# A change to a kernel

A Trainium2 kernel in raw Bass. Each change is traced through the code before it is run; then its result is given, and at the end why.

## The inputs

From the reference program:

~~~python
kernel_name = 'mk_adaln_attn_ffn_d1_seqx_r8_84e520'
~~~

The reference program's inputs, by name, type and shape:

~~~text
x: float32 [32, 32, 512]
itok_B_78_3631: int32 [32]
itok_Bx16_0_63: int32 [32, 16]
itok_B_207_1644: int32 [32]
L0_cond_log_dt: float32 [32]
L0_cond_C: float32 [32, 64, 2]
L0_cond_log_A_real: float32 [32, 64]
L0_cond_A_imag: float32 [32, 64]
L0_cond_D: float32 [32]
L0_attn_w_qkv: float32 [6144, 512]
L0_attn_w_dense: float32 [512, 4096]
L0_cond2_Wq: float32 [4096, 512]
L0_cond2_Wk: float32 [1024, 512]
L0_cond2_Wv: float32 [1024, 512]
L0_cond2_Wo: float32 [512, 4096]
L0_cond2_q_norm_w: float32 [128]
L0_cond2_k_norm_w: float32 [128]
L0_cond2_k_cache: float32 [64, 32, 8, 128]
L0_cond2_v_cache: float32 [64, 32, 8, 128]
L0_ffn_lora_A: float32 [8, 16, 512]
L0_ffn_lora_B: float32 [8, 512, 16]
L0_ffn_W: float32 [512, 512]
L0_ffn_bias: float32 [512]
L0_ffn_lora_weights: float32 [8]
~~~

## The kernel

This version passes the check below. Parts that the changes do not touch are left out, as marked.

~~~python
from contextlib import ExitStack
import numpy as np
import concourse.bass as bass
from concourse import mybir
F32 = mybir.dt.float32
F32R = mybir.dt.float32r
I32 = mybir.dt.int32
ALU = mybir.AluOpType
ACT = mybir.ActivationFunctionType
X = mybir.AxisListType.X
P = 128
B, S, E = 32, 32, 512
TOK = B * S
EC = E // P
TT = TOK // P
HALF = TOK // 2
HQ, HK, D = 32, 8, 128
G = HQ // HK
N_MODES = 64
PAGES, PSIZE, NPP = 64, 32, 16
CACHE = NPP * PSIZE
RUN = 2
GATHERS = CACHE // (P * RUN)
KEYS = CACHE + S
RUN_KEYS = KEYS // RUN
# ... lines 26 to 59 left out
C_COLS = C_RUNPOS + 1
# ... lines 61 to 85 left out
        self.eng, self.sem, self.n = eng, sem, 0
# ... lines 87 to 111 left out
class Weights:
    def __init__(self, ctx, nc):
        self.raw = ctx.enter_context(nc.sbuf_tensor("w_raw", [P, 2, EC, 5 * D], F32))
        self.hi = ctx.enter_context(nc.sbuf_tensor("w_hi", [P, 2, EC, 5 * D], F32R))
        self.lo = ctx.enter_context(nc.sbuf_tensor("w_lo", [P, 2, EC, 5 * D], F32R))
# ... lines 117 to 121 left out
def ssm_conv(nc, io, cst, x_res, y_hi, y_lo, weights, space):
    with ExitStack() as ctx:
        sb = lambda name, shape, dt=F32: ctx.enter_context(nc.sbuf_tensor(name, shape, dt))
        ps = lambda name, shape: ctx.enter_context(nc.psum_tensor(name, shape, F32))
        sem = lambda name: ctx.enter_context(nc.semaphore(name))
# ... lines 127 to 191 left out
        def _(sp):
            sp.dma_start(modes[:, :, :].rearrange("p i h -> p (i h)"), io["modes"]).then_inc(modes_in, 16)
            sp.dma_start(cst[:, :], io["cst"]).then_inc(cst_in, 16)
# ... lines 195 to 200 left out
            sp.dma_start(x_res[:, :, :], io["xT"].rearrange("(c p) n -> p c n", p=P)).then_inc(x_in, 16)
            w_qkv = io["w_qkv_t"].rearrange("(c p) n -> p c n", p=P)
            for n in range(2):
                at = (HQ + HK) * D + n * E
                sp.dma_start(weights.raw[:, n, :, 0:E], w_qkv[:, :, at:at + E]).then_inc(v_weights_in, 16)
# ... lines 206 to 244 left out
        def _(act):
            act.wait_ge(cst_in, 16)
            act.wait_ge(decay_ready, 1)
            for h in range(S):
                ins = nc.scalar.activation(mag[:, h, :], lstep, ACT.Exp, scale=d_re[:, h:h + 1])
                if h % HG == HG - 1:
                    ins.then_inc(mag_ready, 1)
            act.wait_ge(step_angles_ready, 1)
            nc.scalar.activation(step_ang[:, :, :], step_ang[:, :, :], ACT.Sin).then_inc(step_sines_ready, 1)
            def take_kernel(g):
                act.wait_ge(kern_done, g + 1)
                nc.scalar.activation(group(kern, g).rearrange("i h j -> i (h j)"), p_kern[:, g, 0:HG * J_STEPS],
                                     ACT.Copy).then_inc(kern_taken, 1)
# ... lines 258 to 262 left out
            for q in range(S // 4):
                act.wait_ge(y_ready, q + 1)
                nc.scalar.activation(four_heads(y_hi[:, :, :], q), four_heads(y_flat, q), ACT.Copy).then_inc(hi_ready, 1)
                if q < EC:
                    for n, c in v_pieces(q):
                        nc.scalar.activation(weights.hi[:, n, c, 0:E], weights.raw[:, n, c, 0:E], ACT.Copy).then_inc(v_weights_hi, 1)
        @block.vector
        def _(v):
# ... lines 271 to 284 left out
            reduce_angle(step, v, step_ang[:, :, :], step_turns[:, :, :],
                         bc(cst[:, C_SHIFT + NA:C_SHIFT + ANG], 2, [P, 2, S]))
            v.engine_nop().then_inc(step_angles_ready, 1)
            def angles(g):
                step(v.tensor_tensor(group(ang, g), bc(d_im[:, g * HG:(g + 1) * HG], 2, [P, HG, NA]),
                                     bc(lstep, 1, [P, HG, NA]), ALU.mult))
                reduce_angle(step, v, group(ang, g), turns[:, :, :], bc(cst[:, C_SHIFT:C_SHIFT + NA], 1, [P, HG, NA]))
# ... lines 292 to 313 left out
            re_row, im_row = cst[:, C_RE:C_RE + 1], cst[:, C_IM:C_IM + 1]
# ... lines 315 to 321 left out
            def finish(g):
                hs = slice(g * HG, (g + 1) * HG)
# ... lines 324 to 334 left out
            def split_low(q):
                v.wait_ge(hi_ready, q + 1)
                v.tensor_tensor(four_heads(y_lo[:, :, :], q), four_heads(y_flat, q), four_heads(y_hi[:, :, :], q).bitcast(F32),
# ... lines 338 to 342 left out
            for c in range(EC):
                step(v.tensor_scalar(keep[:, c, :], len_f[:, :], cst[:, C_LPOS + c:C_LPOS + c + 1], None, ALU.is_gt))
# ... lines 345 to 350 left out
            for q in range(1, S // 4):
                mask_outputs(q)
                split_low(q - 1)
                if q <= EC:
                    for n, c in v_pieces(q - 1):
                        v.wait_ge(v_weights_hi, n * EC + c + 1)
                        v.tensor_tensor(weights.lo[:, n, c, 0:E], weights.raw[:, n, c, 0:E],
                                        weights.hi[:, n, c, 0:E].bitcast(F32), ALU.subtract).then_inc(v_weights_lo, 1)
# ... lines 359 to 382 left out
                    convolve(s)
                    if s == KERNELS_AFTER.get(g + 2):
                        kernels(g + 2)
def three_pass(pe, out, a_hi, a_lo, b_hi, b_lo, start, stop):
    pe.matmul(out, a_hi, b_hi, start=start, stop=False)
    pe.matmul(out, a_hi, b_lo, start=False, stop=False)
    return pe.matmul(out, a_lo, b_hi, start=False, stop=stop)
def gqa(nc, io, cst, x_res, y_hi, y_lo, weights, tables):
    with ExitStack() as ctx:
        sb = lambda name, shape, dt=F32: ctx.enter_context(nc.sbuf_tensor(name, shape, dt))
        sem = lambda name: ctx.enter_context(nc.semaphore(name))
        w_raw, w_hi, w_lo = weights.raw[:, 0], weights.hi[:, 0], weights.lo[:, 0]
        wd_raw, wd_hi, wd_lo = (a[:, 1, :, 0:E] for a in (weights.raw, weights.hi, weights.lo))
        q_t = sb("q_t", [P, B, G, S])
# ... lines 397 to 400 left out
        v_out = sb("v_out", [P, 2, E])
        probs = sb("probs", [P, 2, B // 2, S])
        probs_t = sb("probs_t", [P, 2, 4, P])
        top = sb("top", [P, 2, B // 2])
        total = sb("total", [P, 2, B // 2])
        p_proj = ctx.enter_context(nc.psum_tensor("p_proj", [P, 2, E], F32))
        p_score = ctx.enter_context(nc.psum_tensor("p_score", [P, 2, 4, P], F32))
        p_val = ctx.enter_context(nc.psum_tensor("p_val", [P, 4, 4, P], F32))
        causal = cst[:, C_CAUSAL:C_CAUSAL + S]
        w_in = sem("w_in")
        w_hi_ready = sem("w_hi_ready")
        w_lo_ready = sem("w_lo_ready")
        wd_in = sem("wd_in")
# ... lines 414 to 421 left out
        x_lo_ready = sem("x_lo_ready")
# ... lines 423 to 430 left out
        unfolded = sem("unfolded")
# ... lines 432 to 447 left out
        second = lambda k: isinstance(k, int) and k == 1
# ... lines 449 to 451 left out
        def _(sp):
# ... lines 453 to 455 left out
            for t in range(VT):
                sp.wait_ge(proj_taken, t + 1)
                sp.dma_start(v_rows[:, t % TT, t // TT * E:(t // TT + 1) * E], v_out[:, t % 2, :]).then_inc(v_stored[t % 2], 16)
            for i in range(2):
                sp.wait_ge(v_stored[i], 16 * VT // 2)
            def body(k, first, last):
# ... lines 462 to 466 left out
                if last:
                    sp.wait_ge(w_lo_ready, EC * HK)
                    sp.dma_start(weights.raw[:, 0, :, 0:E], w_next[:, :, 0:E]).then_inc(w_next_in, 16)
                    sp.wait_ge(wd_lo_ready, G * HK)
                    sp.dma_start(weights.raw[:, 1, :, 0:E], w_next[:, :, E:2 * E]).then_inc(w_next_in, 16)
                else:
                    sp.wait_ge(w_lo_ready, EC * (k + 1))
# ... lines 474 to 477 left out
            tables.load_tables(sp, io)
# ... lines 479 to 481 left out
        def _(act):
            def split_w(k):
                act.wait_ge(w_in, 32 * k + 32)
                act.wait_ge(proj_done, TT if isinstance(k, int) and k == 0 else k * QT + VT)
                nc.scalar.activation(w_hi[:, :, :], w_raw[:, :, :], ACT.Copy).then_inc(w_hi_ready, 1)
            def split_next():
                act.wait_ge(w_next_in, 16)
                act.wait_ge(proj_done, VT + HK * QT)
                nc.scalar.activation(w_hi[:, :, 0:E], w_raw[:, :, 0:E], ACT.Copy).then_inc(w_hi_ready, 1)
            for t in range(VT):
# ... lines 492 to 496 left out
                nc.scalar.activation(v_out[:, t % 2, :], p_proj[:, t % 2, :], ACT.Copy).then_inc(proj_taken, 1)
# ... lines 498 to 500 left out
            def split_values(k, hf):
                act.wait_ge(val_done, 2 * k + hf + 1)
                for j in range(4):
                    nc.scalar.activation(pick(o_hi, hf, j), p_val[:, j, :, :].rearrange("p bg (g s) -> p bg g s", s=S),
                                         ACT.Copy).then_inc(o_hi_ready, 1)
            def split_wd(k):
                act.wait_ge(wd_in, 16 * k + 16)
                if isinstance(k, int) and k == 0:
# ... lines 509 to 511 left out
                for c in range(G):
                    nc.scalar.activation(wd_hi[:, c, :], wd_raw[:, c, :], ACT.Copy).then_inc(wd_hi_ready, 1)
            def body(k, first, last):
                for i in range(QT):
                    act.wait_ge(proj_done, k * QT + VT + i + 1)
                    hf, head = i // (G + 1), i % (G + 1)
                    if head < G:
                        to = q_t[:, hf * B // 2:(hf + 1) * B // 2, head, :]
                    else:
                        to = k_t[:, hf * HALF:(hf + 1) * HALF].rearrange("p (b s) -> p b s", s=S)
                    nc.scalar.activation(to, p_proj[:, i % 2, :].rearrange("p (b s) -> p b s", s=S), ACT.Copy).then_inc(proj_taken, 1)
# ... lines 523 to 543 left out
            for i in range(OT):
                act.wait_ge(out_added, (HK - 1) * OT + i + 3)
                at = slice(i // EC * HALF, (i // EC + 1) * HALF)
                nc.scalar.activation(y_hi[:, i % EC, at], x_res[:, i % EC, at], ACT.Copy).then_inc(x_hi_ready, 1)
        @block.vector
        def _(v):
            flat = lambda a: a.rearrange("p a b -> p (a b)")
            def centre(k, hf):
                n = 2 * k + hf + 1
                v.wait_ge(scores_done, n)
                v.transpose(out=flat(probs[:, hf, :, :]), in_=flat(p_score[:, hf, :, :])).then_inc(unfolded, 1)
                v.wait_ge(unfolded, n)
# ... lines 556 to 575 left out
            def add_out(k, i):
                v.wait_ge(out_done, k * OT + i + 1)
                at = x_res[:, i % EC, i // EC * HALF:(i // EC + 1) * HALF]
                v.tensor_tensor(at, at, p_proj[:, i % 2, :], ALU.add).then_inc(out_added, 1)
# ... lines 580 to 584 left out
            def split_w(k, c):
                cols = slice(0, 5 * D if not isinstance(k, int) or k < HK else E)
                if c == 0:
                    v.wait_ge(w_hi_ready, k + 1)
                v.tensor_tensor(w_lo[:, c, cols], w_raw[:, c, cols], w_hi[:, c, cols].bitcast(F32), ALU.subtract).then_inc(w_lo_ready, 1)
# ... lines 590 to 630 left out
            def split_x(i):
                v.wait_ge(x_hi_ready, i + 1)
                at = slice(i // EC * HALF, (i // EC + 1) * HALF)
                v.tensor_tensor(y_lo[:, i % EC, at], x_res[:, i % EC, at], y_hi[:, i % EC, at].bitcast(F32), ALU.subtract).then_inc(x_lo_ready, 1)
# ... lines 635 to 640 left out
        def _(pe):
            for t in range(VT):
                if t >= 2:
                    pe.wait_ge(proj_taken, t - 1)
                for c in range(EC):
                    at = slice(t % TT * P, (t % TT + 1) * P)
                    last_mm = three_pass(pe, p_proj[:, t % 2, :], y_hi[:, c, at], y_lo[:, c, at],
                                         weights.hi[:, t // TT, c, 0:E], weights.lo[:, t // TT, c, 0:E],
                                         c == 0, c == EC - 1)
                last_mm.then_inc(proj_done, 1)
            def product_tile(k, i, between=lambda: None, final=False):
# ... lines 652 to 658 left out
                to = slice(i % EC * P, (i % EC + 1) * P)
                at = slice(i // EC * HALF, (i // EC + 1) * HALF)
                for g in range(G):
                    if i == 0:
                        pe.wait_ge(wd_lo_ready, G * k + g + 1)
                    last_mm = three_pass(pe, p_proj[:, i % 2, :], wd_hi[:, g, to], wd_lo[:, g, to],
                                         o_hi[:, g, at], o_lo[:, g, at], g == 0, g == G - 1)
                last_mm.then_inc(out_done, 1)
            def scores(k, hf, first):
                if not first:
                    pe.wait_ge(unfolded, 2 * k + hf - 1)
                for bg in range(4):
                    for j in range(4):
                        b = hf * B // 2 + 4 * bg + j
                        mm = pe.matmul(p_score[j * S:(j + 1) * S, hf, bg, :], k_t[:, b * S:(b + 1) * S],
                                       q_t[:, b, :, :].rearrange("p g s -> p (g s)"), start=True, stop=True)
                mm.then_inc(scores_done, 1)
            def values(k, hf, first):
# ... lines 677 to 681 left out
                for n in range(B // 2):
                    bg, j = n // 4, n % 4
                    rows = slice(S * j, S * j + S)
                    mm = pe.matmul(p_val[:, j, bg, :], v_nat[rows, hf * 4 + bg, :], probs_t[rows, hf, bg, :],
                                   start=True, stop=True)
                mm.then_inc(val_done, 1)
            def body(k, first, last):
                for i in range(QT):
                    hf, head = i // (G + 1), i % (G + 1)
# ... lines 691 to 697 left out
                    at = slice(hf * HALF, (hf + 1) * HALF)
                    m = slice(head * D, (head + 1) * D)
                    for c in range(EC):
                        if i == 0:
                            pe.wait_ge(w_lo_ready, EC * k + c + 1)
                        last_mm = three_pass(pe, p_proj[:, i % 2, :], w_hi[:, c, m], w_lo[:, c, m],
                                             y_hi[:, c, at], y_lo[:, c, at], c == 0, c == EC - 1)
                    last_mm.then_inc(proj_done, 1)
# ... lines 706 to 711 left out
                    product_tile(k - 1, i, (lambda: scores(k, 1, first)) if i == 1 else (lambda: None))
                    if i % EC == EC - 1:
                        values(k, i // EC, first)
# ... lines 715 to 725 stand in the diff
        self.pages = sb("pages", [P, B * NPP], I32)
        self.pages_f = sb("pages_f", [P, B * NPP])
        self.len_i = sb("len4_i", [P, B], I32)
        self.len_f = sb("len4_f", [P, B])
        self.rows = sb("rows", [P, B, GATHERS], I32)
# ... lines 731 to 734 left out
        self.norm_w = sb("norm_w", [P, 2, D])
        sem = lambda name: ctx.enter_context(nc.semaphore(name))
        self.table_in = sem("table_in")
# ... lines 738 to 743 stand in the diff
        self.kq_in_0 = sem("kq_in0")
    def page_numbers(self, nc, b):
        return nc.values_load_multi_w_load_instructions(self.pages[0:1, bass.ds(b * NPP, NPP)], engines=(mybir.EngineType.SP,),
# ... lines 747 to 764 left out
    def make_rows(self, v, cst):
# ... lines 766 to 771 left out
        pages = self.pages_f[:, :].rearrange("p (b n) -> p b n", b=B)
        v.tensor_tensor(pages, pages, bc(cst[:, C_RUNPAGE:C_RUNPAGE + NPP], 1, [P, B, NPP]), ALU.mult).then_inc(self.pages_ready, 1)
        v.wait_ge(self.pages_ready, 3)
        v.tensor_reduce(self.rows_f[:, :, :], self.pages_f[:, :].rearrange("p (b g n) -> p b g n", b=B, g=GATHERS), X, ALU.add).then_inc(self.pages_ready, 1)
        v.wait_ge(self.pages_ready, 4)
        v.tensor_scalar(self.rows[:, :, :], self.rows_f[:, :, :], float(PSIZE // RUN), cst[:, C_RUNPOS:C_RUNPOS + 1],
                        ALU.mult, ALU.add).then_inc(self.rows_ready, 1)
def cached_qkv(nc, io, cst, x_res, x_hi, x_lo, weights, tables):
    with ExitStack() as ctx:
        sb = lambda name, shape, dt=F32: ctx.enter_context(nc.sbuf_tensor(name, shape, dt))
        sem = lambda name: ctx.enter_context(nc.semaphore(name))
        w_raw, w_hi, w_lo = (a[:, :, :, 0:E] for a in (weights.raw, weights.hi, weights.lo))
        len_i, norm_w = tables.own_len, tables.norm_w
        pos = sb("pos", [P, TT])
        quarter = sb("quarter", [P, 2])
# ... lines 787 to 791 left out
        eps = sb("eps", [P, 1])
        inv_rms = sb("inv_rms", [P, 4, 4])
        squared = sb("squared", [P, 4, D])
        part_a = sb("part_a", [P, 4, 4, D])
# ... lines 796 to 803 stand in the diff
        w_in = [sem(f"w3_in{i}") for i in range(2)]
        step_s = sem("rot_step")
        angles3 = sem("angles3")
# ... lines 807 to 813 stand in the diff
        rms_ready = sem("rms_ready")
        inv_ready = sem("inv_ready")
        rotated = sem("rotated")
        turned = sem("turned3")
        staged = sem("staged")
        stored = tables.qk_stored
# ... lines 820 to 828 left out
        def _(sp):
            def load_w(n, slot, col):
                if not (isinstance(n, int) and n == 2):
                    sp.wait_ge(lo_piece, (n - 2) * EC)
                sp.dma_start(w_raw[:, slot, :, :], w_all[:, :, bass.ds(col, E)]).then_inc(w_in[slot], 16)
            for t in range(PAIR):
                if t % TT == 4:
                    load_w(t // TT + 2, t // TT, (t // TT + 2) * E)
                sp.wait_ge(tile_taken, t + 1)
                sp.dma_start(v_rows[:, t % TT, t // TT * E:(t // TT + 1) * E], v_out[:, t % 2, :]).then_inc(v_stored[t % 2], 16)
                if t % 2 == 1 and t < TT:
                    c = t // 2
                    sp.dma_start(io["x_mid"].rearrange("(c p) n -> p c n", p=P)[:, c, :], x_res[:, c, :]).then_inc(x_kept, 16)
            def body(m, first, last):
                cols = [sp.snap((2 * m + 2 + i) * E) for i in range(2)]
                to = [sp.snap((2 * m - 2 + i) * P) for i in range(2)]
                for i in range(PAIR):
# ... lines 846 to 851 left out
                    if last and i == TT + 3:
                        sp.wait_ge(x_kept, 16 * EC)
                        sp.wait_ge(stored[0], 16 * ((m - 1) * PAIR // 4 + TT // 4 + 1))
                        tables.load_new(sp, 0, x_res[:, 0, :], tables.keys_0, tables.kq_in_0, qk)
            body(1, True, False)
            _loop(sp, 2, PAIRS - 1, lambda m: body(m, False, False))
            sp.wait_ge(tables.pages_ready, 1)
            tables.load_keys(sp, tables.page_numbers(nc, 0), range(NPP), tables.keys_0, tables.kq_in_0, io["k_pages"])
# ... lines 860 to 863 left out
        def _(act):
            for t in range(PAIR):
                if t == TT:
                    act.wait_ge(angles3, 1)
                    nc.scalar.activation(ang[:, :, :, :], ang[:, :, :, :], ACT.Sin).then_inc(sines3, 1)
                act.wait_ge(tile_done, t + 1)
                if t >= 2:
                    act.wait_ge(v_stored[t % 2], 16 * (t // 2))
                nc.scalar.activation(v_out[:, t % 2, :], p_tile[:, t % 4, :], ACT.Copy).then_inc(tile_taken, 1)
            def split_hi(n, slot, c):
                if c == 0:
                    act.wait_ge(w_in[slot], 8 * (n - slot))
                    act.wait_ge(tile_done, (n - 1) * TT)
                nc.scalar.activation(w_hi[:, slot, c, :], w_raw[:, slot, c, :], ACT.Copy).then_inc(hi_piece, 1)
            def put(m, i):
                u = (m - 1) * PAIR + i
                act.wait_ge(turned, u + 1)
                if not (isinstance(u, int) and u < 4):
                    act.wait_ge(stored[i % 4], 4 * (u - i % 4))
                elif u == 0:
                    act.wait_ge(x_kept, 16 * EC)
                nc.scalar.activation(stage[:, i % 4, :, :, :].rearrange("p b h s -> p h b s"),
                                     p_turn[:, i % 2, :, :].rearrange("p h (b s) -> p h b s", s=S), ACT.Copy).then_inc(staged, 1)
            def body(m, first, last):
                for i in range(PAIR):
                    act.wait_ge(tile_done, m * PAIR + i + 1)
                    for h in range(4):
                        ins = nc.scalar.activation(squared[:, h, :], p_tile[:, i % 4, h * D:(h + 1) * D], ACT.Square,
                                                   accum_out=squares[:, i % 4, h:h + 1])
                    ins.then_inc(squares_ready, 1)
                    act.wait_ge(squares_ready, (m - 1) * PAIR + i + 1)
                    nc.scalar.activation(rms[:, i % 4, :], squares[:, i % 4, :], ACT.Sqrt, bias=eps[:, :], scale=1.0 / D).then_inc(rms_ready, 1)
                    if i >= LAG:
                        put(m, i - LAG)
                    elif not first:
# ... lines 899 to 905 left out
        def _(pool):
            def split_lo(n, slot, c):
                pool.wait_ge(hi_piece, (n - 1) * EC + c + 1)
                nc.gpsimd.tensor_tensor(w_lo[:, slot, c, :], w_raw[:, slot, c, :], w_hi[:, slot, c, :].bitcast(F32),
# ... lines 910 to 913 left out
            def rotate(m, i):
                pool.wait_ge(tile_taken, m * PAIR + i + 1)
# ... lines 916 to 927 left out
            pool.wait_ge(tables.rows_ready, 1)
            nc.gpsimd.tensor_copy(tables.rows_now[:, 0, :], tables.rows[:, 0, :]).then_inc(tables.rows_placed, 1)
            pool.wait_ge(tables.rows_placed, 1)
# ... lines 931 to 933 left out
        def _(v):
            step = Chain(v, step_s)
            def split_hi(n, slot, c):
                if c == 0 and n == 2:
                    v.wait_ge(w_in[slot], 16)
                    v.wait_ge(tile_done, TT)
                v.tensor_copy(w_hi[:, slot, c, :], w_raw[:, slot, c, :]).then_inc(hi_piece, 1)
            for c in range(EC):
                split_hi(1, 1, c)
            tables.make_rows(v, cst)
            v.wait_ge(len_in, 16 * 6)
            step(v.tensor_copy(pos[:, :], len_i[:, :]))
            step(v.tensor_scalar(pos[:, :], pos[:, :], cst[:, C_SPOS:C_SPOS + 1], None, ALU.add))
# ... lines 947 to 949 left out
            for f in range(2):
                step(v.tensor_tensor(ang[:, f, :, :], bc(pos[:, :], 2, [P, TT, D // 2]),
                                     bc(cst[:, C_INVF:C_INVF + D // 2], 1, [P, TT, D // 2]), ALU.mult))
# ... lines 953 to 957 left out
            for which in range(2):
                for f in range(2):
                    for hf in range(2):
                        at = slice(hf * D // 2, (hf + 1) * D // 2)
                        w = bc(norm_w[:, which, at], 1, [P, TT, D // 2])
                        step(v.tensor_tensor(rot[:, which, f, :, at], ang[:, f, :, :], w, ALU.mult))
                step(v.tensor_scalar(rot[:, which, 1, :, D // 2:D], rot[:, which, 1, :, D // 2:D], -1.0, None, ALU.mult))
            def scale_and_rotate(m, i, key):
                u = (m - 1) * PAIR + i
                halves = lambda a: a.rearrange("p (f d) -> p f d", f=2)
                v.wait_ge(rms_ready, u + 1)
                v.reciprocal(inv_rms[:, i % 4, :], rms[:, i % 4, :]).then_inc(inv_ready, 1)
                v.wait_ge(inv_ready, u + 1)
                if not (isinstance(u, int) and u < 4):
                    v.wait_ge(turned, u - 3)
                for h in range(4):
                    inv = inv_rms[:, i % 4, h:h + 1]
                    head = p_tile[:, i % 4, h * D:(h + 1) * D]
                    v.scalar_tensor_tensor(out=part_a[:, i % 4, h, :], in0=head, scalar=inv, in1=rot[:, key, 0, i % TT, :],
                                           op0=ALU.mult, op1=ALU.mult)
                    ins = v.scalar_tensor_tensor(out=halves(part_b[:, i % 4, h, :])[:, ::-1, :], in0=halves(head), scalar=inv,
                                                 in1=halves(rot[:, key, 1, i % TT, :]), op0=ALU.mult, op1=ALU.mult)
                ins.then_inc(tile_taken, 1)
            def tiles(m, key):
# ... lines 982 to 985 left out
            tiles(1, 1)
            _loop(v, 2, PAIRS, lambda m: tiles(m, 0))
        @block.tensor
# ... lines 989 to 994 stand in the diff
                    pe.wait_ge(tile_taken, t - 3)
                rows = slice(i % TT * P, (i % TT + 1) * P)
                for c in range(EC):
                    mm = three_pass(pe, p_tile[:, i % 4, :], x_hi[:, c, rows], x_lo[:, c, rows],
                                    w_hi[:, i // TT, c, :], w_lo[:, i // TT, c, :], c == 0, c == EC - 1)
                mm.then_inc(tile_done, 1)
            def turn(m, i):
                u = (m - 1) * PAIR + i
                pe.wait_ge(rotated, u + 1)
                if not (isinstance(u, int) and u < 2):
                    pe.wait_ge(staged, u - 1)
                for h in range(4):
                    mm = pe.transpose(p_turn[:, i % 2, h, :], part_a[:, i % 4, h, :], ident)
                mm.then_inc(turned, 1)
# ... lines 1009 to 1021 left out
class OutputWeights:
    def __init__(self, ctx, nc):
        self.raw = ctx.enter_context(nc.sbuf_tensor("wo_raw", [P, 2, G, E], F32))
        self.hi = ctx.enter_context(nc.sbuf_tensor("wo_hi", [P, 2, G, E], F32R))
        self.lo = ctx.enter_context(nc.sbuf_tensor("wo_lo", [P, 2, G, E], F32R))
        self.out_stored = [ctx.enter_context(nc.semaphore(f"out_stored{i}")) for i in range(2)]
        self.head_0 = ctx.enter_context(nc.sbuf_tensor("o_head_0", [P, B, G * S], F32))
        self.p_val = ctx.enter_context(nc.psum_tensor("p4_val", [P, 4, E], F32))
# ... lines 1030 to 1035 left out
    def split_first(self, v, g):
        at = slice(g * S, (g + 1) * S)
        raw = self.head_0[:, 0:B // 2, at]
        v.tensor_copy(self.first_hi[:, :, at], raw).then_inc(self.first_hi_ready, 1)
        v.wait_ge(self.first_hi_ready, g + 1)
        v.tensor_tensor(self.first_lo[:, :, at], raw, self.first_hi[:, :, at].bitcast(F32), ALU.subtract).then_inc(self.first_lo_ready, 1)
    def take_values(self, nc, act, outs, slot, after):
        act.wait_ge(self.new_done, after + 1)
        nc.scalar.activation(outs[:, slot, :].rearrange("p (f h n) -> p f h n", f=2, h=4),
                             self.p_val[:, :, 0:2 * P].rearrange("p h (f n) -> p f h n", f=2), ACT.Copy).then_inc(self.out_ready, 1)
# ... lines 1046 to 1048 left out
def cached_attention(nc, io, cst, x_res, wo, tables):
    with ExitStack() as ctx:
        sb = lambda name, shape, dt=F32: ctx.enter_context(nc.sbuf_tensor(name, shape, dt))
        sem = lambda name: ctx.enter_context(nc.semaphore(name))
        NEW = 4
        keys = (tables.keys_0, sb("keys_1", [P, NPP + 1, HK, S]))
        vals = sb("vals", [P, 2, GATHERS, RUN * HK * D])
        vals_new = sb("vals_new", [P, 2, HK // NEW, D])
        queries, outs = x_res[:, 0:2, :], x_res[:, 2:4, :]
# ... lines 1058 to 1060 left out
        rows, rows_now = tables.rows, tables.rows_now
# ... lines 1062 to 1071 left out
        p_score = ctx.enter_context(nc.psum_tensor("p4_score", [P, 3 * E], F32))
        p_turn = ctx.enter_context(nc.psum_tensor("p4_turn", [P, 4, P], F32))
        p_val = wo.p_val
        ident = cst[:, C_ID:C_ID + P]
        kq_in = (tables.kq_in_0, sem("kq_in1"))
# ... lines 1077 to 1079 left out
        len_f = tables.len_f
        rows_placed = tables.rows_placed
# ... lines 1082 to 1109 left out
        ENDS = (slice(0, RUN_KEYS), slice(RUN_KEYS, KEYS))
        MIDDLES = (slice(RUN_KEYS, KEYS), slice(0, RUN_KEYS))
        FROM = (E - RUN_KEYS, 2 * E - RUN_KEYS)
        score_at = lambda n, part: p_score[:, FROM[n] + part.start:FROM[n] + part.stop]
# ... lines 1114 to 1116 left out
        QUERY_AT = {1: slice(P, HQ * S // 2), HK // 2: slice(HQ * S // 2, HQ * S)}
# ... lines 1118 to 1122 left out
        def _(sp):
            def store(m, slot):
                sp.wait_ge(out_ready, 2 * m + slot + 1)
                b = sp.snap(2 * m + slot) if not isinstance(m, int) else 2 * m + slot
                wo.store_batch(sp, o_dram, outs, b, slot)
            def body(m, first):
                for slot in range(2):
                    b = 2 * m + slot
                    done = kq_in[slot]
                    if first and slot == 1:
                        for i in range(4):
                            sp.wait_ge(tables.qk_stored[i], QK_STORES)
                    if not (first and slot == 0):
                        numbers = tables.page_numbers(nc, b)
                    if not first:
                        sp.wait_ge(k_lo_ready, (b - 1) * SPLITS)
                    if not (first and slot == 0):
                        tables.load_new(sp, b, queries[:, slot, :], keys[slot], done, qk)
# ... lines 1141 to 1151 left out
        def _(pool):
            v_flat = v_pages.rearrange("o (t r) n -> (o t) (r n)", r=RUN)
            def gather(to, rows, source, done):
                pool.indirect_dma_start(to, None, source, bass.IndirectOffsetOnAxis(ap=rows, axis=0)).then_inc(done, 16)
# ... lines 1156 to 1159 left out
            def body(m, first):
                for slot in range(2):
# ... lines 1162 to 1164 left out
                    if not (first and slot == 0):
# ... lines 1166 to 1168 left out
                        nc.gpsimd.tensor_copy(rows_now[:, slot, :], rows[:, bass.ds(row, 1), :].rearrange("p o n -> p (o n)")).then_inc(rows_placed, 1)
# ... lines 1170 to 1181 left out
        def _(act):
            def split_hi(m, i):
# ... lines 1184 to 1191 left out
                if k in QUERY_AT:
                    nc.scalar.activation(q_hi[:, slot, QUERY_AT[k]], queries[:, slot, QUERY_AT[k]], ACT.Copy).then_inc(q_hi_ready, 1)
                nc.scalar.activation(in_runs(k_hi[:, i % 2, :]), of_head(keys[slot], k), ACT.Copy).then_inc(k_hi_ready, 1)
# ... lines 1195 to 1199 left out
            def take_turned(m, i):
# ... lines 1201 to 1204 left out
                nc.scalar.activation(probs_t[:, i % 2, :, :], p_turn[:, :, :], ACT.Copy).then_inc(turned_taken, 1)
# ... lines 1206 to 1312 left out
        def _(pe):
            def scores(m, i):
# ... lines 1315 to 1323 left out
                def product(part):
                    if k == 0:
                        at = slice(part.start // RUN_KEYS * PSIZE // RUN, part.stop // RUN_KEYS * PSIZE // RUN)
# ... lines 1327 to 1335 left out
            def transposes(m, i):
# ... lines 1337 to 1340 left out
                for n in range(4):
                    at = n % RUN * RUN_KEYS + n // RUN * P
                    mm = pe.transpose(p_turn[:, n, :], probs[:, i % 8, at:at + P], ident)
# ... lines 1344 to 1349 left out
            def values(m, i):
# ... lines 1351 to 1360 left out
                for c in range(4):
                    mm = pe.matmul(p_val[:, h, half * P:(half + 1) * P], vals[:, slot, c // RUN, c % RUN * HK * D + k * D:c % RUN * HK * D + (k + 1) * D], probs_t[:, i % 2, c, :],
                                   start=(c == 0 and half == 0), stop=False, skip_group_check=True)
                mm.then_inc(val_done, 1)
                if k == HK - 1:
                    pe.wait_ge(new_taken, n + 1)
                    for a in range(HK):
                        at, f = slice(a % NEW * S, (a % NEW + 1) * S), a // NEW
                        mm = pe.matmul(p_val[:, a % NEW, f * P:(f + 1) * P], vals_new[at, slot, f, :], probs_nt[at, f, :],
# ... lines 1370 to 1381 left out
def output_ffn(nc, io, x_res, wo):
    with ExitStack() as ctx:
        sb = lambda name, shape, dt=F32: ctx.enter_context(nc.sbuf_tensor(name, shape, dt))
        sem = lambda name: ctx.enter_context(nc.semaphore(name))
# ... lines 1386 to 1389 left out
        w_raw, w_hi, w_lo = wo.raw, wo.hi, wo.lo
# ... lines 1391 to 1396 left out
        p_out = ctx.enter_context(nc.psum_tensor("p_out", [P, 4, E], F32))
# ... lines 1398 to 1405 left out
        w_lo_ready = sem("w5_lo_ready")
# ... lines 1407 to 1429 left out
        def _(sp):
# ... lines 1431 to 1441 left out
            def body(m, first, last):
                for slot in range(2):
                    k = 2 * m + slot
                    oc, wr = sp.snap(k * P + 2 * P), sp.snap(k * G + 2 * G)
                    if not (first and slot == 0):
                        sp.wait_ge(w_lo_ready, k)
# ... lines 1448 to 1451 left out
            sp.dma_start(x_res[:, :, :], io["x_mid"].rearrange("(c p) n -> p c n", p=P)).then_inc(x_back, 16)
            _loop(sp, 1, PAIRS - 1, lambda m: body(m, False, False))
            rows = io["out_t"].rearrange("(c p) n -> p c n", p=P)
            for i in range(OT):
                sp.wait_ge(final_ready, i + 1)
                sp.dma_start(rows[:, i % EC, tokens[i // EC]], x_res[:, i % EC, tokens[i // EC]]).then_inc(final_out, 16)
            sp.wait_ge(final_out, 16 * OT)
        @block.scalar
        def _(act):
            def body(m, first, last):
                for slot in range(2):
# ... lines 1463 to 1469 left out
                    if not start:
                        nc.scalar.activation(w_hi[:, slot, :, :], w_raw[:, slot, :, :], ACT.Copy).then_inc(w_hi_ready, 1)
                        act.wait_ge(o_in[slot], 16 * (m + slot))
                    for hf in range(2):
# ... lines 1474 to 1480 left out
                        nc.scalar.activation(o_hi[:, halves[hf], :], o_raw[slot][:, halves[hf], :], ACT.Copy).then_inc(o_hi_ready, 1)
# ... lines 1482 to 1486 left out
            nc.scalar.activation(w_hi[:, 0, :, :], w_ffn[:, :, :], ACT.Copy).then_inc(ffn_hi_ready, 1)
            for i in range(OT):
# ... lines 1489 to 1491 left out
                nc.scalar.activation(y_part(o_hi, i), y3[:, i % EC, tokens[i // EC]], ACT.Copy).then_inc(y_hi_ready, 1)
        @block.gpsimd
        def _(pool):
            def split_lo(m, slot):
                pool.wait_ge(w_hi_ready, 2 * m + slot)
                nc.gpsimd.tensor_tensor(w_lo[:, slot, :, :], w_raw[:, slot, :, :], w_hi[:, slot, :, :].bitcast(F32),
                                        ALU.subtract).then_inc(w_lo_ready, 1)
# ... lines 1499 to 1504 left out
        def _(v):
# ... lines 1506 to 1518 left out
            def body(m, first, last):
                for slot in range(2):
                    k = 2 * m + slot
                    for i in range(OT):
                        v.wait_ge(out_done, OT * k + i + 1)
                        at = y3[:, i % EC, tokens[i // EC]]
                        if first and slot == 0:
                            v.tensor_copy(at, p_out[:, i % 4, :]).then_inc(out_added, 1)
                        else:
                            v.tensor_tensor(at, at, p_out[:, i % 4, :], ALU.add).then_inc(out_added, 1)
                        if first and slot == 1 and i == 0:
                            scale_lora()
                        if last and slot == 1:
                            if i < EC:
                                v.wait_ge(ffn_hi_ready, 1)
                                v.tensor_tensor(w_lo[:, 0, i, :], w_ffn[:, i, :], w_hi[:, 0, i, :].bitcast(F32), ALU.subtract).then_inc(ffn_lo_ready, 1)
# ... lines 1535 to 1550 left out
            for i in range(OT):
                v.wait_ge(ffn_done, i + 1)
                at = x_res[:, i % EC, tokens[i // EC]]
                v.scalar_tensor_tensor(out=at, in0=p_out[:, i % 4, :], scalar=bias[:, i % EC:i % EC + 1], in1=at,
                                       op0=ALU.add, op1=ALU.add).then_inc(final_ready, 1)
        @block.tensor
        def _(pe):
            def body(m, first, last):
                for slot in range(2):
                    k = 2 * m + slot
                    if not (first and slot == 0):
                        pe.wait_ge(w_lo_ready, k)
                    for i in range(OT):
# ... lines 1564 to 1567 left out
                        to = slice(i % EC * P, (i % EC + 1) * P)
                        bs = halves[i // EC]
                        for g in range(G):
                            gs = slice(g * S, (g + 1) * S)
# ... lines 1572 to 1575 left out
                            mm = three_pass(pe, p_out[:, i % 4, :], w_hi[:, slot, g, to], w_lo[:, slot, g, to],
                                            hi, lo, g == 0, g == G - 1)
                        mm.then_inc(out_done, 1)
# ... lines 1579 to 1581 left out
            for c in range(EC):
                mm = pe.matmul(p_lora[:, c, :], lora_a[:, c * P:(c + 1) * P], lora_b[:, :], start=True, stop=True)
            mm.then_inc(lora_done, 1)
            _loop(pe, 1, PAIRS, lambda m: body(m, False, False))
            pe.wait_ge(ffn_lo_ready, EC)
            for i in range(OT):
# ... lines 1588 to 1592 left out
                for c in range(EC):
                    to = slice(i % EC * P, (i % EC + 1) * P)
                    mm = three_pass(pe, p_out[:, i % 4, :], w_hi[:, 0, c, to], w_lo[:, 0, c, to],
                                    y_part(o_hi, i // EC * EC + c), y_part(o_lo, i // EC * EC + c), c == 0, c == EC - 1)
                mm.then_inc(ffn_done, 1)
def layouts(inputs):
# ... lines 1599 to 1604 left out
    return {
# ... lines 1606 to 1627 left out
        "cst": constants(),
    }
def build(nc, io):
    io["kpad"] = nc.dram_tensor("kpad", (S * (P + E),), F32, kind="Internal").ap()
    io["v_attn"] = nc.dram_tensor("v_attn", (TOK, HK * D), F32, kind="Internal").ap()
    io["v_new"] = nc.dram_tensor("v_new", (TOK, HK * D), F32, kind="Internal").ap()
    io["qk_new"] = nc.dram_tensor("qk_new", (B, D, (HK + HQ) * S), F32, kind="Internal").ap()
    io["x_mid"] = nc.dram_tensor("x_mid", (E, TOK), F32, kind="Internal").ap()
    io["o_new"] = nc.dram_tensor("o_new", (B, D, HQ * S), F32, kind="Internal").ap()
    with ExitStack() as ctx:
        cst = ctx.enter_context(nc.sbuf_tensor("cst", [P, C_COLS], F32))
        x_res = ctx.enter_context(nc.sbuf_tensor("x_res", [P, EC, TOK], F32))
        tables = PageTables(ctx, nc)
        with ExitStack() as ctx2:
            y_hi = ctx2.enter_context(nc.sbuf_tensor("y_hi", [P, EC, TOK], F32R))
            y_lo = ctx2.enter_context(nc.sbuf_tensor("y_lo", [P, EC, TOK], F32R))
            weights = Weights(ctx2, nc)
            ssm_conv(nc, io, cst, x_res, y_hi, y_lo, weights, tables.keys_0)
            gqa(nc, io, cst, x_res, y_hi, y_lo, weights, tables)
            cached_qkv(nc, io, cst, x_res, y_hi, y_lo, weights, tables)
        wo = OutputWeights(ctx, nc)
        cached_attention(nc, io, cst, x_res, wo, tables)
        output_ffn(nc, io, x_res, wo)
def kernel(**inputs):
    import concourse.bacc as bacc
    from concourse.bass_utils import run_bass_kernel_spmd
    nc = bacc.Bacc("TRN2", target_bir_lowering=False, num_devices=1)
    arrays, io = {}, {}
    for name, a in layouts(inputs).items():
        arrays[f"in_{name}"] = a
        io[name] = nc.dram_tensor(f"in_{name}", a.shape, mybir.dt.from_np(a.dtype), kind="ExternalInput").ap()
    io["out_t"] = nc.dram_tensor("out_t", (E, TOK), F32, kind="ExternalOutput").ap()
# ... lines 1660 to 1662 left out
~~~

## The check

Each version is built for the chip and then run in the instruction-level simulator with its race detector on. The run must end, and the outputs must be finite and agree with the reference within bounds. A version can fail by a data race, a semaphore race, a deadlock, NaN or inf, wrong values, a read of memory that it has not written, or a refusal by the build. The simulator fills memory that was never written with NaN and refuses most reads of bytes that still belong to an earlier tile.

## Change 1, to the kernel above

~~~diff
--- before.py
+++ after.py
@@ -715,11 +715,21 @@
             heads(body, pe)
             for i in range(OT):
                 product_tile(HK - 1, i, final=True)
+            pe.wait_ge(w_lo_ready, EC * (HK + 1))
+            pe.wait_ge(x_lo_ready, EC)
+            pe.wait_ge(unfolded, 2 * HK)
+            for t in range(EARLY):
+                at = slice(t * P, (t + 1) * P)
+                for c in range(EC):
+                    last_mm = three_pass(pe, p_score[:, t, :, :].rearrange("p b n -> p (b n)"), y_hi[:, c, at], y_lo[:, c, at],
+                                         w_hi[:, c, 0:E], w_lo[:, c, 0:E], c == 0, c == EC - 1)
+                last_mm.then_inc(tables.tile_done, 1)
 def _loop(eng, start, end, body):
     with eng.Fori(start, end) as i:
         body(i)
 QKV_CHUNKS = (HQ + 2 * HK) * D // E
 LAG = 3
+EARLY = 2
 class PageTables:
     def __init__(self, ctx, nc):
         sb = lambda name, shape, dt=F32: ctx.enter_context(nc.sbuf_tensor(name, shape, dt))
@@ -738,6 +748,7 @@
         self.len_ready = sem("len_ready")
         self.own_in = sem("own_in")
         self.qk_stored = [sem(f"qk_stored{i}") for i in range(4)]
+        self.tile_done = sem("tile_done")
         self.pages_ready = sem("pages_ready")
         self.rows_ready = sem("rows_ready")
         self.rows_placed = sem("rows_placed")
@@ -796,8 +807,8 @@
         part_b = sb("part_b", [P, 4, 4, D])
         stage = x_res[:, 2:4, :].rearrange("p c (i b h s) -> p (c i) b h s", i=2, b=4, h=4)
         v_out = sb("v3_out", [P, 2, E])
+        p_turn = ctx.enter_context(nc.psum_tensor("p_turn", [P, 2, 4, P], F32))
         p_tile = ctx.enter_context(nc.psum_tensor("p_tile", [P, 4, E], F32))
-        p_turn = ctx.enter_context(nc.psum_tensor("p_turn", [P, 2, 4, P], F32))
         ident = cst[:, C_ID:C_ID + P]
         len_in = tables.own_in
         x_kept = sem("x_kept")
@@ -807,7 +818,7 @@
         sines3 = sem("sines3")
         hi_piece = sem("hi_piece")
         lo_piece = sem("lo_piece")
-        tile_done = sem("tile_done")
+        tile_done = tables.tile_done
         tile_taken = sem("tile_taken")
         v_stored = [sem(f"v3_stored{i}") for i in range(2)]
         squares_ready = sem("squares_ready")
@@ -989,6 +1000,8 @@
         def _(pe):
             def project(m, i):
                 t = m * PAIR + i
+                if isinstance(t, int) and t < EARLY:
+                    return
                 if i % TT == 0 and not (isinstance(t, int) and t == 0):
                     pe.wait_ge(lo_piece, (2 * m + i // TT) * EC)
                 if not (isinstance(t, int) and t < 4):
~~~

### Trace

1. The diff, hunk by hunk.
- Hunk 1: after the last `product_tile(HK - 1, i, final=True)`, the PE of `gqa` waits on `w_lo_ready`, `x_lo_ready` and `unfolded`. It then runs token tiles 0 and 1 of the next phase into `p_score[:, t]`, incrementing `tables.tile_done`. `EARLY = 2` is a module name.
- Hunk 2: the semaphore `tile_done` is created in `PageTables`.
- Hunk 3: `p_turn` is allocated before `p_tile`.
- Hunk 4: `tile_done` becomes an alias of the table's semaphore.
- Hunk 5: `project` returns at once for a Python int t < 2.

2. Banks. In `gqa`, `p_proj` [P,2,512] fp32 takes 2 banks, `p_score` [P,2,4,128] takes 2, and `p_val` [P,4,4,128] takes 4, which is 8 in all. Allocated in order, these are banks 0-1, 2-3 and 4-7. In `cached_qkv`, `p_turn` [P,2,4,128] now takes 0-1 and `p_tile` [P,4,512] takes 2-5. So `p_tile[:, 0]` is bank 2, which is `p_score[:, 0]`, and `p_tile[:, 1]` is bank 3, which is `p_score[:, 1]`. With the old order they would have been banks 0 and 1, so the swap is what makes the handover match. This assumes that no longer-lived PSUM tensor sits below. `OutputWeights`, with its `p_val`, is built only after `cached_qkv`, and the printed part of `PageTables` has no PSUM tensor.

3. Column order inside a bank. `p_score[:, t, :, :].rearrange("p b n -> p (b n)")` is [P,512], contiguous and exactly 2 KiB. `p_tile[:, t % 4, :]` reads the same 512 columns. One matmul output stays within one bank, as the Trainium skill's PSUM page requires.

4. Could the early write hit `p_score` before its last reader is done? The reader is `v.transpose(... in_=flat(p_score[:, hf, :, :])).then_inc(unfolded, 1)`, with n = 2k+hf+1. For k=7, hf=1 that gives n=16. The new wait is `2 * HK` = 16. The following `v.wait_ge(unfolded, n)` fits one increment per call, so 16 is met only by the last transpose. Both banks are then free of DVE reads. Earlier writes to these banks are from the same PE, whose matmuls complete in program order.

5. Stale `has_written` bits: the scores matmuls left bits set on these banks. The first matmul of each early group has start = (c == 0), which clears the bank on all four quadrants because the output has 128 partitions. Later passes accumulate. Each group has its own bank, so neither clears the other's bits.

6. Activations. The early tiles read `y_hi[:, c, at]` for tokens 0..127 and 128..255, c = 0..3. `split_x(i)` writes chunk i % 4 of tokens i//4*512 onward, so i = 0..3 covers all four chunks of tokens 0..511. `x_lo_ready` >= 4 therefore covers everything read. `y_hi` is covered too, as `split_x` first does `v.wait_ge(x_hi_ready, i + 1)`. The writes still to come, i = 4..7, touch tokens 512..1023 and are disjoint from the reads.

7. Weights. The reads are `w_hi[:, c, 0:E]`, with `w_hi = weights.hi[:, 0]`. `cached_qkv` reads `w_hi[:, i // TT, c, :]`, which is slot 0 for t < 8, over the same columns 0:E. The data is column block 0 of `w_next`, loaded by `w_next[:, :, 0:E]`. ACT's `split_next` raises `w_hi_ready` to 9 after 8 normal splits. DVE's `split_w(8, c)` waits for 9 at c == 0 and increments per chunk. `w_lo_ready` ends at 4*8 + 4 = 36, and the new wait is `EC * (HK + 1)` = 36. The call sites of `split_w(HK, c)` are left out, but `split_w` handles k = HK explicitly with `else E`. The next phase also starts with slot 0 already split: its first DVE split is `split_hi(1, 1, c)`.

8. Can the PE waits close a cycle? Before them the PE has issued every projection, score, value and product tile. `split_next` needs `proj_done` VT + HK*QT, which is met by then. `split_x` needs `x_hi_ready`, and ACT's turns for i = 0..3 need `out_added` of 59 to 62, produced by DVE from product tiles already issued. The ACT threshold for i = 7 is 56+7+3 = 66, more than the HK*OT = 64 from `add_out`. An extra increment of `out_added` must stand in lines left out, since ACT already makes this wait before the change. No printed DVE or ACT wait asks for anything the PE issues after its new waits.

9. `tile_done` counts. Tile 0 brings it to 1 and tile 1 to 2, in PE order. In the next phase `project` skips t = 0 and 1; t = 2 gives 3, and the last PAIR tile, t = 15, gives 16. ACT's `act.wait_ge(tile_done, t + 1)` for t = 0 passes on the tile that filled bank 2. A middle trip, t = 8, waits for 9. In the loop, m*PAIR+i+1 stays aligned. All increments come from one engine in order, so no mix can meet a wait. The semaphore lives in the outer context, so the exit from `gqa` does not release it.

10. Slot reuse in the next phase. t = 4 writes `p_tile[:, 0]`, bank 2, after `tile_taken` >= 1, which is ACT's copy of tile 0; t = 5 waits for 2. t = 2 and 3 write banks 4-5, formerly `p_val`, last read by DVE's `split_values`. `p_turn` takes banks 0-1, formerly `p_proj`, last read by `add_out`. Is the boundary still strong enough? Before the change t = 0 wrote bank 0 after the same boundary, and t = 2 wrote bank 2. Banks 4-5 need ACT's `val_done` reads and DVE's reads behind them finished: the final product tiles use `o_hi`/`o_lo` built from them, and `add_out` must finish before `split_x`. The PE also passed `x_lo_ready` >= 4, which follows ACT's `y_hi` copies; those sit behind `split_values` on ACT's in-order queue. For `p_turn`, the first `turn` needs `rotated`, which follows DVE and ACT work of the new phase on in-order queues.

11. Overwrites of the early operands. The next write to `w_hi` slot 0 is split n = 2, with `v.wait_ge(tile_done, TT)` = 8, past both early tiles. `w_lo` slot 0 follows through `hi_piece`. The raw load for n = 2 touches only `w_raw`, which the PE never reads. The printed code shows no other write to `y_hi` or `y_lo` for these tokens.

12. The skip in `project`. It removes six groups' worth of nothing but the two moved tiles and their increments. For t = 0 and 1 the two waits below were inactive, so no wait is lost. t = 8 still waits for `lo_piece` >= 4. With a loop register `isinstance` is false and nothing is skipped. "Six groups' worth" above is a slip: exactly two groups are removed.

13. Operands: stationary and moving are F32R in SBUF, the output fp32 in PSUM, the same types as `project`. `tables` is a parameter of `gqa`, and `EARLY` is bound before either function is called. One more semaphore is live in `gqa`, and no SBUF is added.

14. Weighing: no fault was found. The riskiest access is the read of `p_tile[:, 0:2]`, whose bytes were written under the name `p_score`. The reordered `psum_tensor` lines close its address, and `act.wait_ge(tile_done, t + 1)` closes its ordering. What remains open is how the allocator places the tensors and the unseen call sites. The forecast is a pass.

Verdict before the run: it passes the check (chance of passing: 85 in 100).

### Result

The version read memory that it had not written, or went out of bounds.

~~~text
RuntimeError: Attempt to read data for psum tensor p_tile (id: 7) accessed memory that's potentially conflicting with
  - p_score (line 407, 
~~~

## Trying a fix

The message refuses a read through `p_tile` (id 7) because the bytes conflict with `p_score`; 407 is the line that allocates `p_score`, and the text is cut after it. Hunk 1 fills tiles 0 and 1 through `p_score[:, t, :, :]`. Hunk 5 makes `project` skip t = 0 and 1, so nothing has written `p_tile[:, 0:2, :]` under its own name when `cached_qkv` first reads it. Matching banks, which hunk 3 arranges, do not carry ownership between tensors. The repair needs one allocation alive over both phases. `gqa` fills all 8 banks, so its two score banks and two projection banks become views of a shared four-bank `p_tile`, beside the four of `p_val`. Allocating it after `ssm_conv` leaves that phase's PSUM alone. Operands and `tile_done` are already shared.

~~~diff
--- before.py
+++ after.py
@@ -388,5 +388,5 @@
     pe.matmul(out, a_hi, b_lo, start=False, stop=False)
     return pe.matmul(out, a_lo, b_hi, start=False, stop=stop)
-def gqa(nc, io, cst, x_res, y_hi, y_lo, weights, tables):
+def gqa(nc, io, cst, x_res, y_hi, y_lo, weights, tables, p_tile):
     with ExitStack() as ctx:
         sb = lambda name, shape, dt=F32: ctx.enter_context(nc.sbuf_tensor(name, shape, dt))
@@ -404,6 +404,6 @@
         top = sb("top", [P, 2, B // 2])
         total = sb("total", [P, 2, B // 2])
-        p_proj = ctx.enter_context(nc.psum_tensor("p_proj", [P, 2, E], F32))
-        p_score = ctx.enter_context(nc.psum_tensor("p_score", [P, 2, 4, P], F32))
+        p_proj = p_tile[:, 2:4, :]
+        p_score = p_tile[:, 0:2, :].rearrange("p a (b n) -> p a b n", n=P)
         p_val = ctx.enter_context(nc.psum_tensor("p_val", [P, 4, 4, P], F32))
         causal = cst[:, C_CAUSAL:C_CAUSAL + S]
@@ -788,5 +788,5 @@
         v.tensor_scalar(self.rows[:, :, :], self.rows_f[:, :, :], float(PSIZE // RUN), cst[:, C_RUNPOS:C_RUNPOS + 1],
                         ALU.mult, ALU.add).then_inc(self.rows_ready, 1)
-def cached_qkv(nc, io, cst, x_res, x_hi, x_lo, weights, tables):
+def cached_qkv(nc, io, cst, x_res, x_hi, x_lo, weights, tables, p_tile):
     with ExitStack() as ctx:
         sb = lambda name, shape, dt=F32: ctx.enter_context(nc.sbuf_tensor(name, shape, dt))
@@ -809,5 +809,4 @@
         v_out = sb("v3_out", [P, 2, E])
         p_turn = ctx.enter_context(nc.psum_tensor("p_turn", [P, 2, 4, P], F32))
-        p_tile = ctx.enter_context(nc.psum_tensor("p_tile", [P, 4, E], F32))
         ident = cst[:, C_ID:C_ID + P]
         len_in = tables.own_in
@@ -1657,6 +1656,7 @@
             weights = Weights(ctx2, nc)
             ssm_conv(nc, io, cst, x_res, y_hi, y_lo, weights, tables.keys_0)
-            gqa(nc, io, cst, x_res, y_hi, y_lo, weights, tables)
-            cached_qkv(nc, io, cst, x_res, y_hi, y_lo, weights, tables)
+            p_tile = ctx2.enter_context(nc.psum_tensor("p_tile", [P, 4, E], F32))
+            gqa(nc, io, cst, x_res, y_hi, y_lo, weights, tables, p_tile)
+            cached_qkv(nc, io, cst, x_res, y_hi, y_lo, weights, tables, p_tile)
         wo = OutputWeights(ctx, nc)
         cached_attention(nc, io, cst, x_res, wo, tables)
~~~

Tiles 0 and 1 are now written and read in one live tensor, in slots 0 and 1. PSUM use is 4 + 4 banks in `gqa` and 4 + 2 in `cached_qkv`, and `p_tile` is released before `OutputWeights`. Tiles 2 and 3 now follow `p_proj` in its banks, and `p_turn` follows `p_val`, both across the phase boundary. The risks are left-out uses that need a tensor rather than a view, and a fault hidden so far. A pass is likely. Chance of passing: 84 in 100.

The patched version passed the check.

The run confirms that one allocation over both phases clears the refusal and that the uses of `p_proj` and `p_score` accept views; the patched version was not run on a chip. The patch only quiets the check: it adds no wait, keeps both early tiles and the same matmuls, and changes only which allocation and banks they use. It gives up the separate projection and score tensors, and with them the need for hunk 3's order. Sharing only the two score banks would leave `p_proj` alone, but the four slots of `p_tile` would then lie in two tensors and its uses would have to choose between them. No run tested the `p_proj` view alone.

## Why change 1 failed

The deciding rule is the check's own: most reads, under a later tensor, of bytes that still belong to an earlier one are refused, even at the same address. Before the change, `project` wrote tiles 0 and 1 through `p_tile` itself, and readers waited on `tile_done`, so every slot was written under its own name before its first read.

A chip has no tensor names. If both names start at the same bank, as in-order allocation gives (2-3), the `tile_done` wait orders write and read and the data would be right.

On a chip. Only the checker objects to this; by the code and the pages no harm to the result on a chip follows (not run).

The trace in hindsight. Step 14 went wrong. It named the very access, "bytes were written under the name `p_score`", and then closed it with the reordered `psum_tensor` lines. An equal address was taken as enough. Step 2 had set this up with "the swap is what makes the handover match".

The printed code and check were enough to foresee it: the two `psum_tensor` calls stand each in its function's own `ExitStack`. Step 12 looked at the skipped tiles for lost waits only, not for the lost first write under the new name.

Step 3 compared column order and bank size, which matters on the chip but answers nothing about ownership. The bank sums, the `unfolded` count of 16, the `w_lo_ready` count of 36 and the `tile_done` counts stand on a recount.

To carry over. When a change hands PSUM data from one phase to the next, check that writer and reader use one allocation that lives across both. Under this check, reading the handed-over data through a second tensor at the same banks, before anything is written under its name, fails however well the semaphores order the accesses.
